# A change to a kernel

A Trainium2 kernel in Tile for eight cores. Each change is traced through the code before it is run; then its result is given, and at the end why.

## The inputs

From the reference program:

~~~python
kernel_name = 'mk_seq_postln_d2_jaxref_r8_f10104'
~~~

The reference program's inputs, by name, type and shape, before any split over the cores:

~~~text
L0_attn_hidden_states: bfloat16 [2, 1024, 256]
L0_attn_Wqkv_w: bfloat16 [4096, 256]
L0_attn_Wqkv_b: bfloat16 [4096]
L0_attn_lambda_q1: bfloat16 [128]
L0_attn_lambda_k1: bfloat16 [128]
L0_attn_lambda_q2: bfloat16 [128]
L0_attn_lambda_k2: bfloat16 [128]
L0_attn_subln_w: bfloat16 [256]
L0_attn_out_w: bfloat16 [256, 2048]
L0_attn_out_b: bfloat16 [256]
L0_ffn_W1: bfloat16 [1024, 256]
L0_ffn_W2: bfloat16 [256, 1024]
L0_ffn_W3: bfloat16 [1024, 256]
L1_attn_Wq: bfloat16 [256, 256]
L1_attn_bq: bfloat16 [256]
L1_attn_Wk: bfloat16 [256, 256]
L1_attn_bk: bfloat16 [256]
L1_attn_Wv: bfloat16 [256, 256]
L1_attn_bv: bfloat16 [256]
L1_attn_Wo: bfloat16 [256, 256]
L1_attn_bo: bfloat16 [256]
L1_ffn_w12: bfloat16 [8, 256, 256]
L1_ffn_w3: bfloat16 [8, 256, 128]
L1_ffn_router_w: bfloat16 [8, 256]
L1_ffn_expert_bias: bfloat16 [8]
L1_ffn_sw1: bfloat16 [1024, 256]
L1_ffn_sw2: bfloat16 [1024, 256]
L1_ffn_sw3: bfloat16 [256, 1024]
~~~

## The kernel

This version passes the check below. Parts that the changes do not touch are left out, as marked.

~~~python
import math
import numpy as np
import concourse.bass as bass
from concourse import mybir
from concourse.libnrt import (
    PhysicalAddress,
    get_dma_mask_from_physical,
    logical_to_physical_core_id,
)
BF = mybir.dt.bfloat16
HF = mybir.dt.float16
F32 = mybir.dt.float32
# ... lines 13 to 15 left out
POOL = mybir.EngineType.Pool
LAMBDA_INIT = 0.8 - 0.6 * math.exp(-0.3)
EPS = 1e-5
# ... lines 19 to 48 left out
def _transfer(pa, mask, sem, src, dst):
    return bass.RemoteDMATransfer(
        dma_engine_mask=mask,
        srcs=[src],
        dsts=[bass.Dst(dst, rid=pa.rid, pnc=pa.pnc, write_sem=sem)],
        alu_op=bass.HOSTGEN_ALU_COPY,
    )
def kernel(tc, ins, outs):
# ... lines 57 to 70 left out
    for hr in range(4):
# ... lines 72 to 74 left out
        for hr in range(4):
# ... lines 76 to 78 left out
    for hr in range(4):
# ... lines 80 to 82 left out
    for hr in range(4):
# ... lines 84 to 90 left out
        for ht in range(4):
# ... lines 92 to 106 left out
    with ExitStack() as es:
        wp = es.enter_context(tc.sbuf_pool(name="wp", bufs=1))
        sm = es.enter_context(tc.sbuf_pool(name="sm", bufs=3))
        wk = es.enter_context(tc.sbuf_pool(name="wk", bufs=2))
# ... lines 111 to 116 left out
        def S_tile():
            return pS.tile([128, 2, 512], F32, name="ps_s", tag="s")
        pool = {}
        def O_tile():
            return pool["o"].tile([128, 512], F32, name="ps_o", tag="o")
# ... lines 122 to 129 left out
        w1T = wp.tile([128, 2, 1024], BF, name="w1T")
        w3T = wp.tile([128, 2, 1024], BF, name="w3T")
        w2T = l0.tile([128, 8, 256], BF, name="w2T")
        sw1T = wp.tile([128, 2, 1024], BF, name="sw1T")
        sw2T = wp.tile([128, 2, 1024], BF, name="sw2T")
        sw3T = wp.tile([128, 8, 256], BF, name="sw3T")
        w12T = wp.tile([128, 2, 2048], BF, name="w12T")
# ... lines 137 to 161 left out
        ident, m0, hadt = (ct[:, 128 * i : 128 * i + 128] for i in range(3))
# ... lines 163 to 182 left out
        for f, t_, n in ((G, wqr, "Wq"), (G, wkr, "Wk"), (D, wvr, "Wv"), (D, wor, "Wo")):
            f(out=t_[:], in_=ins["L1_attn_" + n][:, :].rearrange("(a p) n -> p a n", p=128))
        bqk = wp.tile([128, 6], BF, name="bqk")
        for i, n in enumerate(("bq", "bk", "bv")):
            D(out=bqk[:, 2 * i : 2 * i + 2], in_=ins["L1_attn_" + n][:].rearrange("(a p) -> p a", p=128))
        bo = wp.tile([128, 256], BF, name="bo")
        D(out=bo[:], in_=ins["L1_attn_bo"][:].partition_broadcast(128))
        rwT = wp.tile([128, 2, 8], BF, name="rwT")
        for a in range(2):
            D(out=rwT[:, a, :], in_=ins["L1_ffn_router_w"][:, 128 * a : 128 * a + 128].rearrange("e p -> p e"))
        eb = wp.tile([128, 8], BF, name="eb")
        D(out=eb[:], in_=ins["L1_ffn_expert_bias"][:].partition_broadcast(128))
        onesf = wp.tile([128, 128], F32, name="onesf")
        nc.vector.memset(onesf[:], 1.0)
        warm = wp.tile([128, 512], BF, name="warm")
        nc.vector.memset(warm[:], 0.0)
# ... lines 199 to 213 stand in the diff
            )
            nc.vector.tensor_scalar(out=y[:].bitcast(I32), in0=y[:].bitcast(I32), scalar1=0x5F3759E0, scalar2=None, op0=ALU.add)
            for w in (v, v4):
                q = sm.tile([128, 1], F32, name="rs_q")
                nc.vector.scalar_tensor_tensor(out=q[:], in0=y[:], scalar=w[:], in1=y[:], op0=ALU.mult, op1=ALU.mult)
                z = sm.tile([128, 1], F32, name="rs_y")
# ... lines 220 to 234 stand in the diff
                nc.tensor.transpose(tp[:, e, :], src[:, 128 * e : 128 * e + 128], ident)
            nc.scalar.copy(dst, tp[:])
        vbase = (0, 672, 768, 128)
        v1p = [wp.tile([128, 4, 1408], HF, name=f"v1p{t}") for t in range(2)]
        def v_of(t, kk, h):
            g, r = divmod(h, 4)
            w0 = 160 * g + vbase[r] - 32 * r
            return v1p[t][:, kk, w0 : w0 + 128]
        for t in range(2):
            for kk in range(4):
                (nc.gpsimd if t else nc.vector).memset(v1p[t][:, kk], 0.0)
# ... lines 246 to 251 stand in the diff
        qkvbf = wp.tile([128, 6], F32, name="qkvbf")
        nc.vector.tensor_copy(qkvbf[:], qkvb[:])
        qT = [l0.tile([128, 4, 512], BF, name=f"qT{t}") for t in range(2)]
        kT = [l0.tile([128, 2, 512], BF, name=f"kT{t}") for t in range(2)]
# ... lines 256 to 258 left out
        def evac(dst, src, bcol, on_act):
            if on_act:
                nc.scalar.activation(dst, src, AF.Identity, bias=qkvbf[:, bcol : bcol + 1])
            else:
                nc.vector.tensor_scalar(out=dst, in0=src, scalar1=qkvbf[:, bcol : bcol + 1], scalar2=None, op0=ALU.add)
        def proj_k(qb):
            ps = S_tile()
            for m in range(2):
                for a in range(2):
                    nc.tensor.matmul(ps[:, m, :], lhsT=wkT[:, a, 128 * m : 128 * m + 128], rhs=xT[qb][:, a, :], start=a == 0, stop=a == 1)
            for m in range(2):
                evac(kT[qb][:, m, :], ps[:, m, :], 4 + m, False)
        def proj_q(qb, hp):
            ps = S_tile()
            for m in range(2):
                h = 2 * hp + m
                for a in range(2):
                    nc.tensor.matmul(
                        ps[:, m, :],
                        lhsT=wqT[:, a, 128 * h : 128 * h + 128],
                        rhs=xT[qb][:, a, :].rearrange("p (i j c) -> p i c j", i=4, c=4),
                        start=a == 0,
                        stop=a == 1,
# ... lines 282 to 289 stand in the diff
                    for a in range(2):
                        nc.tensor.matmul(ps[:, m, 0:256], lhsT=xT[qb][:, a, 128 * i : 128 * i + 128], rhs=wvT[:, a, :], start=a == 0, stop=a == 1)
                nc.vector.tensor_tensor(
                    out=va[qb][:, 2 * ih : 2 * ih + 2, 0:256],
                    in0=ps[:, :, 0:256],
                    in1=vb[:].unsqueeze(1).broadcast_to([128, 2, 256]),
                    op=ALU.add,
# ... lines 297 to 304 stand in the diff
                ps = S_tile()
                for m in range(2):
                    nc.tensor.matmul(
                        ps[:, m, c0:512],
                        lhsT=kT[kt // 4][:, m, 128 * (kt % 4) : 128 * (kt % 4) + 128],
                        rhs=qT[qb][:, 2 * hp + m, c0:512],
                        start=True,
                        stop=True,
                    )
                nc.scalar.activation(pt[:, :, c0:512], ps[:, :, c0:512], AF.Exp, scale=scale)
                if 128 * kt >= 512 * qb:
                    nc.vector.tensor_tensor(
                        out=pt[:, :, c0 : c0 + 128],
                        in0=pt[:, :, c0 : c0 + 128],
                        in1=m0.unsqueeze(1).broadcast_to([128, 2, 128]),
                        op=ALU.mult,
                    )
# ... lines 322 to 328 stand in the diff
                om = O_tile()
                o.append(om)
                for kt in range(i + 1):
                    nc.tensor.matmul(
                        om[:, 0:257],
                        lhsT=pts[qb, hp, kt][:, m, col : col + 128],
                        rhs=va[kt // 4][:, kt % 4, 0:257],
                        start=kt == 0,
                        stop=kt == i,
                    )
                nc.vector.reciprocal(rlall[:, i, hp, m : m + 1], om[:, 256:257])
                if m == 1:
                    t2 = sm.tile([128, 256], F32, name="t2")
# ... lines 342 to 356 stand in the diff
        snd = l0.tile([128, 8, 256], HF, name="snd")
        owT = l0.tile([128, 4, 256], HF, name="owT")
        def outproj(i):
            op = pool["x"].tile([128, 256], F32, name="op", tag="x")
# ... lines 361 to 367 stand in the diff
        cur = bA
        steps = []
        for st, h in enumerate((1, 2, 4)):
            sv = (w2T, bA, bB)[st][:].rearrange("p (n two h) d -> p n two h d", two=2, h=h)
            dv = (bA, bB, bA)[st][:].rearrange("p (n two h) d -> p n two h d", two=2, h=h)
            for n in range(8 // (2 * h)):
                for j in range(h):
                    for o_, op in ((0, ALU.add), (1, ALU.subtract)):
                        steps.append((dv[:, n, o_, j], sv[:, n, 0, j], sv[:, n, 1, j], op))
        def butterfly(n):
            for o_, a_, b_, op in steps[:n]:
                nc.gpsimd.tensor_tensor(out=o_, in0=a_, in1=b_, op=op)
            del steps[:n]
# ... lines 381 to 387 stand in the diff
            return es.enter_context(
                tc.collective(replica_groups=GROUPS, shared_outs=[r1[0][:], r1[1][:], G2[0][:], G2[1][:], ev[0][:], ev[1][:]], sems=6)
            )
        def group_send(make):
            for arm in tc.SwitchCoreId([POOL], n=128):
# ... lines 393 to 395 left out
                for pieces in make(me % 4):
                    cc.remote_dma_fused([_transfer(pa, m, sem.sem, src(r % 4), dst) for r, pa, m in tg for sem, src, dst in [pieces]])
        def send_partial(i):
            def make(me):
                yield (
                    cc.sems[i // 4],
                    lambda r: snd[32 * r : 32 * r + 32, i, :],
                    r1[i // 4][32 * (i % 4) : 32 * (i % 4) + 32, me, :],
                )
            group_send(make)
        qkb = wp.tile([128, 2, 4], F32, name="qkb")
        qcb = wp.tile([128, 4, 256], F32, name="qcb")
        wop = wp.tile([128, 4, 256], HF, name="wop")
        bvob = wp.tile([128, 256], F32, name="bvob")
        def l1_constants():
            for par in range(2):
                ps = pool["x"].tile([128, 4], F32, name="ps_b", tag="x")
                nc.tensor.matmul(ps[:], lhsT=cl[:, 128 + 128 * par : 256 + 128 * par], rhs=bqk[:, 0:4], start=True, stop=True)
                nc.vector.tensor_copy(qkb[:, :, par::2], ps[:].rearrange("p (n a) -> p n a", n=2))
                pw = O_tile()
                nc.tensor.matmul(pw[:], lhsT=cl[:, 128 + 128 * par : 256 + 128 * par], rhs=wor[:], start=True, stop=True)
                nc.vector.tensor_copy(wop[:, par::2, :], pw[:].rearrange("p (a n) -> p a n", a=2))
            nc.vector.tensor_scalar(out=qkb[:, 0, :], in0=qkb[:, 0, :], scalar1=0.25, scalar2=None, op0=ALU.mult)
            for ht in range(4):
                nc.gpsimd.tensor_scalar(out=qcb[:, ht, :], in0=cd[:, 256 * ht : 256 * ht + 256], scalar1=qkb[:, 0, ht : ht + 1], scalar2=None, op0=ALU.add)
            bvr = wp.tile([128, 2, 128], BF, name="bvr")
            nc.vector.tensor_copy(bvr[:], bqk[:, 4:6].unsqueeze(2).broadcast_to([128, 2, 128]))
            pb = pool["x"].tile([128, 256], F32, name="ps_bv", tag="x")
            for a in range(2):
                nc.tensor.matmul(pb[:], lhsT=bvr[:, a, :], rhs=wor[:, a, :], start=a == 0, stop=a == 1)
# ... lines 426 to 432 stand in the diff
        P_ = nc.gpsimd
        prep = []
        for t_, s_ in ((wqp, wqr), (wkp, wkr)):
            for a in range(2):
                prep.append((P_.memset, t_[:, a], 0.0))
                prep.append((P_.tensor_copy, t_[:, a, :, 0:16], s_[:, a, :].rearrange("p (h d) -> p h d", d=16)))
        prep.append((P_.tensor_copy, lself[:], cl[:, 0:128]))
        prep.append((P_.tensor_copy, hmf[:], cl[:, 1408:1420]))
        for t in range(2):
            prep.append((lambda o_, a_, b_: P_.tensor_tensor(out=o_, in0=a_, in1=b_, op=ALU.add), xob[:, t, :], xown[:, t, :], outb[:]))
        def l1_prep(n):
            for f, *args in prep[:n]:
                f(*args)
            del prep[:n]
        def lambdas():
            lp = wp.tile([128, 2], F32, name="lp")
            lv = lamt[:].rearrange("p (a b) -> p a b", b=2)
            nc.gpsimd.tensor_tensor(out=lp[:].unsqueeze(2), in0=lv[:, :, 0:1], in1=lv[:, :, 1:2], op=ALU.mult)
            lps = pool["x"].tile([128, 2], F32, name="lps", tag="x")
            nc.tensor.matmul(lps[:], lhsT=onesf[:], rhs=lp[:], start=True, stop=True)
            le = wp.tile([128, 2], F32, name="le")
            nc.scalar.activation(le[:], lps[:], AF.Exp)
            nc.gpsimd.tensor_scalar(out=nlam[:], in0=le[:, 0:1], scalar1=le[:, 1:2], scalar2=LAMBDA_INIT, op0=ALU.subtract, op1=ALU.add)
            subs = wp.tile([128, 2], F32, name="subs")
# ... lines 457 to 548 stand in the diff
        pool["o"] = es.enter_context(tc.psum_pool(name="pO2", bufs=2, reuse_waits="tile"))
        pool["x"] = es.enter_context(tc.psum_pool(name="pX2", bufs=2, reuse_waits="tile"))
        l1 = es.enter_context(tc.sbuf_pool(name="l1", bufs=1, reuse_waits="tile"))
# ... lines 552 to 558 stand in the diff
                        ps[:, 128 * ht : 128 * ht + 128], lhsT=wqp[:, a, 4 * ht : 4 * ht + 4, :], rhs=x2T[t][:, a, :], start=a == 0, stop=a == 1
                    )
            q2 = l1.tile([128, 4, 128], HF, name="q2", bufs=2)
            nc.vector.scalar_tensor_tensor(
                out=q2[:], in0=ps[:].rearrange("p (h j) -> p h j", h=4), scalar=0.25, in1=qcb[:, :, 128 * t : 128 * t + 128], op0=ALU.mult, op1=ALU.add
            )
            for hr in range(4):
                nc.vector.tensor_scalar(out=q2m[t][:, hr], in0=q2[:], scalar1=hmf[:, hr : hr + 1], scalar2=None, op0=ALU.mult)
        def l1_kv(t):
            G3 = l1.tile([128, 2, 512], HF, name="G3", bufs=2)
            for a in range(2):
                (nc.vector.tensor_copy if a else nc.gpsimd.tensor_copy)(
                    G3[:, a, :].rearrange("p (k r j) -> p r k j", r=4, j=32),
# ... lines 572 to 578 stand in the diff
                    out=k1[t][:, ht, :], in0=ps[:, :], scalar=qkb[:, 1, ht : ht + 1], in1=kc[:, 512 * t : 512 * t + 512], op0=ALU.add, op1=ALU.add
                )
            for kp in range(2):
                ps = S_tile()
                for j in range(2):
                    kt = 2 * kp + j
                    for a in range(2):
                        nc.tensor.matmul(ps[:, j, 0:256], lhsT=G3[:, a, 128 * kt : 128 * kt + 128], rhs=wvr[:, a, :], start=a == 0, stop=a == 1)
                for r in range(4):
                    src = ps[:, :, 0:256].rearrange("p j (g r d) -> p j g r d", r=4, d=16)[:, :, :, r, :]
                    dst = v1p[t][:, 2 * kp : 2 * kp + 2, vbase[r] : vbase[r] + 640].rearrange("p j (g w) -> p j g w", w=160)[:, :, :, 0:16]
# ... lines 590 to 596 stand in the diff
            nc.vector.tensor_tensor(out=dst, in0=dst, in1=m, op=ALU.mult)
        def l1_score(ps, t, kh, h, base):
            ht, hr = divmod(h, 4)
            for kk in range(4):
                lo = 32 * kk if kh == t else 0
                c0 = base + (starts[kk] if kh == t else 128 * kk)
                nc.tensor.matmul(
                    ps[:, c0 : c0 + 128 - lo], lhsT=k1[kh][:, ht, 128 * kk : 128 * kk + 128], rhs=q2m[t][:, hr, ht, lo:128], start=True, stop=kh != t or h >= STEEP
                )
                if kh == t and h < STEEP:
                    nc.tensor.matmul(ps[:, c0 : c0 + 32], lhsT=ident, rhs=cd[:, 1344:1376], start=False, stop=True)
        def l1_pv(ot, t, kh, h, pt, base, first, last):
            hr = h % 4
            for kk in range(4):
                lo = 32 * kk if kh == t else 0
                c0 = base + (starts[kk] if kh == t else 128 * kk)
                nc.tensor.matmul(
# ... lines 614 to 666 stand in the diff
            for a in range(2):
                nc.tensor.matmul(pl[:], lhsT=x3T[t][:, a, :], rhs=rwT[:, a, :], start=a == 0, stop=a == 1)
            sc = sm.tile([128, 8], F32, name="sc")
            nc.scalar.activation(sc[:], pl[:], AF.Tanh, scale=0.5)
            nc.vector.tensor_scalar(out=sc[:], in0=sc[:], scalar1=0.5, scalar2=0.5, op0=ALU.mult, op1=ALU.add)
            se = sm.tile([128, 8], F32, name="se")
            nc.vector.tensor_tensor(out=se[:], in0=sc[:], in1=eb[:], op=ALU.add)
            mx = sm.tile([128, 8], F32, name="mx")
            mi = sm.tile([128, 8], mybir.dt.uint32, name="mi")
            nc.vector.max_with_indices(out_max=mx[:], out_indices=mi[:], in_=se[:])
            mf = sm.tile([128, 8], F32, name="mf")
            nc.vector.tensor_copy(mf[:], mi[:])
            k0 = sm.tile([128, 8], F32, name="k0")
            nc.vector.scalar_tensor_tensor(out=k0[:], in0=hmf[:, 4:12], scalar=mf[:, 0:1], in1=sc[:], op0=ALU.is_equal, op1=ALU.mult)
            k1_ = sm.tile([128, 8], F32, name="k1_")
            nc.vector.scalar_tensor_tensor(out=k1_[:], in0=hmf[:, 4:12], scalar=mf[:, 1:2], in1=sc[:], op0=ALU.is_equal, op1=ALU.mult)
            nc.vector.tensor_tensor(out=k0[:], in0=k0[:], in1=k1_[:], op=ALU.add)
            su = sm.tile([128, 1], F32, name="su")
            nc.vector.reduce_sum(su[:], k0[:], axis=AX.X)
            nc.vector.tensor_scalar(out=su[:], in0=su[:], scalar1=1e-9, scalar2=None, op0=ALU.add)
# ... lines 687 to 737 stand in the diff
~~~

## The check

Each version is built for the chip and then run in the instruction-level simulator with its race detector on. The run must end, and the outputs must be finite and agree with the reference within bounds. A version can fail by a data race, a semaphore race, a deadlock, NaN or inf, wrong values, a read of memory that it has not written, or a refusal by the build. The simulator fills memory that was never written with NaN and refuses most reads of bytes that still belong to an earlier tile. Tile gives a tile its slot at its first write; tiles of one tag take their slots in the order in which the code first writes them, while other ready work may be reordered; a deadlock over slots is found when the kernel is built.

## Change 1, to the kernel above

~~~diff
--- before.py
+++ after.py
@@ -199,15 +199,17 @@
         wps = S_tile()
         for _ in range(9):
             nc.tensor.matmul(wps[:, 0, :], lhsT=warm[:, 0:128], rhs=warm[:], start=True, stop=True)
+        nhalf = wp.tile([128, 1], F32, name="nhalf")
+        nc.vector.memset(nhalf[:], -0.5)
         epst = wp.tile([128, 1], F32, name="epst")
         nc.vector.memset(epst[:], EPS)
         nc.scalar.preload_act_table_set("natural_log_exp_and_others")
         I32 = mybir.dt.int32
-        def rsqrt_eps(var):
+        def rsqrt_eps(var, eps, mul=1.0):
             v = sm.tile([128, 1], F32, name="rs_v")
-            nc.vector.tensor_scalar(out=v[:], in0=var, scalar1=16.0, scalar2=16.0 * EPS, op0=ALU.mult, op1=ALU.add)
+            nc.vector.tensor_scalar(out=v[:], in0=var, scalar1=16.0 * mul, scalar2=16.0 * eps, op0=ALU.mult, op1=ALU.add)
             v4 = sm.tile([128, 1], F32, name="rs_v4")
-            nc.vector.tensor_scalar(out=v4[:], in0=var, scalar1=4.0, scalar2=4.0 * EPS, op0=ALU.mult, op1=ALU.add)
+            nc.vector.tensor_scalar(out=v4[:], in0=var, scalar1=4.0 * mul, scalar2=4.0 * eps, op0=ALU.mult, op1=ALU.add)
             y = sm.tile([128, 1], F32, name="rs_y")
             nc.vector.tensor_scalar(
                 out=y[:].bitcast(I32), in0=v[:].bitcast(I32), scalar1=1, scalar2=-1, op0=ALU.logical_shift_right, op1=ALU.bitwise_xor
@@ -220,15 +222,20 @@
                 nc.vector.scalar_tensor_tensor(out=z[:], in0=q[:], scalar=3.0, in1=y[:], op0=ALU.subtract, op1=ALU.mult)
                 y = z
             return y
-        def layernorm(dst, src_ps, resid):
-            y = sm.tile([128, 256], F32, name="ln_y")
-            nc.vector.tensor_tensor(out=y[:], in0=src_ps, in1=resid, op=ALU.add)
+        def layernorm(dst, ps, mul=1.0, on_pool=True):
             st = sm.tile([128, 6], F32, name="ln_st")
-            nc.vector.bn_stats(out=st[:], in_=y[:])
+            nc.vector.bn_stats(out=st[:], in_=ps)
             mv = sm.tile([128, 2], F32, name="ln_mv")
             nc.vector.bn_aggr(out=mv[:], in_=st[:])
-            rs = rsqrt_eps(mv[:, 1:2])
-            nc.vector.tensor_scalar(out=dst, in0=y[:], scalar1=mv[:, 0:1], scalar2=rs[:], op0=ALU.subtract, op1=ALU.mult)
+            eps = EPS / mul**2
+            if on_pool:
+                v = sm.tile([128, 1], F32, name="ln_v")
+                nc.vector.tensor_scalar(out=v[:], in0=mv[:, 1:2], scalar1=eps, scalar2=None, op0=ALU.add)
+                rs = sm.tile([128, 1], F32, name="ln_rs")
+                nc.gpsimd.tensor_tensor(out=rs[:], in0=v[:], in1=nhalf[:], op=ALU.pow)
+            else:
+                rs = rsqrt_eps(mv[:, 1:2], eps)
+            nc.vector.tensor_scalar(out=dst, in0=ps, scalar1=mv[:, 0:1], scalar2=rs[:], op0=ALU.subtract, op1=ALU.mult)
         def transposed(src, dst):
             tp = pool["x"].tile([128, 2, 128], HF, name="tp", tag="x")
             for e in range(2):
@@ -246,6 +253,8 @@
             for b0 in vbase:
                 ones = v1p[t][:, :, b0 : b0 + 640].rearrange("p k (g w) -> p k g w", w=160)[:, :, :, 16:17]
                 (nc.gpsimd if t else nc.vector).memset(ones, 1.0)
+        ident2 = wp.tile([128, 128], HF, name="ident2")
+        nc.vector.tensor_scalar(out=ident2[:], in0=ident, scalar1=2.0, scalar2=None, op0=ALU.mult)
         r1 = [wp.tile([128, 4, 256], HF, name=f"r1{t}") for t in range(2)]
         G2 = [wp.tile([128, 4, 2, 128], HF, name=f"G2{t}") for t in range(2)]
         ev = [wp.tile([128, 8, 256], BF, name=f"ev{t}") for t in range(2)]
@@ -282,8 +291,8 @@
                     )
             for m in range(2):
                 evac(qT[qb][:, 2 * hp + m, :], ps[:, m, :], 2 * hp + m, m == 0)
-        def proj_v(qb):
-            for ih in range(2):
+        def proj_v(qb, ihs):
+            for ih in ihs:
                 ps = S_tile()
                 for m in range(2):
                     i = 2 * ih + m
@@ -297,8 +306,8 @@
                 )
         scale = 128**-0.5
         pts = {}
-        def scores(qb, hp):
-            for kt in range(4 * qb + 4):
+        def score(qb, hp, kts):
+            for kt in kts:
                 c0 = max(0, 128 * kt - 512 * qb)
                 pt = l0.tile([128, 2, 512], BF, name="pt", bufs=14)
                 pts[qb, hp, kt] = pt
@@ -322,7 +331,8 @@
         nlam = wp.tile([128, 1], F32, name="nlam")
         rlall = wp.tile([128, 8, 2, 2], F32, name="rlall")
         oTs = {}
-        def pv(i, hp):
+        ods, obs = {}, {}
+        def pvA(i, hp):
             qb, col = i // 4, 128 * (i % 4)
             o = []
             for m in (1, 0):
@@ -342,15 +352,24 @@
                     nc.vector.tensor_scalar(out=t2[:], in0=om[:, 0:256], scalar1=rlall[:, i, hp, 1:2], scalar2=nlam[:], op0=ALU.mult, op1=ALU.mult)
             od = sm.tile([128, 256], F32, name="od")
             nc.vector.scalar_tensor_tensor(out=od[:], in0=o[1][:, 0:256], scalar=rlall[:, i, hp, 0:1], in1=t2[:], op0=ALU.mult, op1=ALU.subtract)
+            ods[i, hp] = od
+        def pvB(i, hp):
+            od = ods.pop((i, hp))
             sq = sm.tile([128, 256], BF, name="sq")
             ss = sm.tile([128, 1], F32, name="ss")
             nc.scalar.activation(sq[:], od[:], AF.Square, accum_out=ss[:])
             rr = sm.tile([128, 1], F32, name="rr")
-            lg = sm.tile([128, 1], F32, name="lg")
-            nc.scalar.activation(lg[:], ss[:], AF.Ln, scale=1.0 / 256, bias=epst[:])
-            nc.scalar.activation(rr[:], lg[:], AF.Exp, scale=-0.5)
+            if i >= 4 and hp:
+                rr = rsqrt_eps(ss[:], EPS, 1.0 / 256)
+            else:
+                lg = sm.tile([128, 1], F32, name="lg")
+                nc.scalar.activation(lg[:], ss[:], AF.Ln, scale=1.0 / 256, bias=epst[:])
+                nc.scalar.activation(rr[:], lg[:], AF.Exp, scale=-0.5)
             ob = sm.tile([128, 256], HF, name="ob")
             nc.vector.tensor_scalar(out=ob[:], in0=od[:], scalar1=rr[:], scalar2=None, op0=ALU.mult)
+            obs[i, hp] = ob
+        def pvC(i, hp):
+            ob = obs.pop((i, hp))
             if (i, 0) not in oTs:
                 oTs[i, 0] = l0.tile([128, 4, 128], HF, name="oTs", bufs=5)
             transposed(ob, oTs[i, 0][:, 2 * hp : 2 * hp + 2, :])
@@ -361,7 +380,7 @@
             for e in range(4):
                 nc.tensor.matmul(op[:], lhsT=oTs[i, 0][:, e, :], rhs=owT[:, e, :], start=e == 0, stop=e == 3)
             nc.vector.tensor_copy(snd[:, i, :], op[:])
-        es.enter_context(tc.manual_schedule(engines={POOL}))
+        es.enter_context(tc.manual_schedule(engines={POOL, mybir.EngineType.PE, mybir.EngineType.Activation}))
         bA = l0.tile([128, 8, 256], HF, name="bA")
         bB = l0.tile([128, 8, 256], HF, name="bB")
         w2h = wp.tile([128, 8, 256], HF, name="w2h")
@@ -381,7 +400,7 @@
         def fold_w2(a):
             ps = O_tile()
             nc.tensor.matmul(ps[:], lhsT=hadt, rhs=cur[:, 2 * a : 2 * a + 2, :], start=True, stop=True)
-            nc.scalar.activation(w2h[:, 2 * a : 2 * a + 2, :], ps[:].rearrange("p (a b) -> p a b", a=2), AF.Copy, scale=1.0 / 32)
+            nc.scalar.activation(w2h[:, 2 * a : 2 * a + 2, :], ps[:].rearrange("p (a b) -> p a b", a=2), AF.Copy, scale=1.0 / 64)
         def enter():
             for n_, t_ in enumerate((xT[0], xT[1], wkT, wqT, wvT, outwT, w1T, w3T, w2T, sw1T, sw2T, sw3T, w12T, we3T)):
                 nc.gpsimd.tensor_copy(r1[0][0:1, 0, n_ : n_ + 1], t_[0:1, 0, 0:1])
@@ -426,7 +445,7 @@
             nc.vector.tensor_tensor(out=bvob[:], in0=pb[:], in1=bo[:], op=ALU.add)
         wqp = wp.tile([128, 2, 16, 32], BF, name="wqp")
         wkp = wp.tile([128, 2, 16, 32], BF, name="wkp")
-        xob = wp.tile([128, 2, 256], F32, name="xob")
+        xob = wp.tile([128, 2, 256], HF, name="xob")
         lself = wp.tile([128, 128], F32, name="lself")
         hmf = wp.tile([128, 12], F32, name="hmf")
         kc = cl[:, 384:1408]
@@ -457,92 +476,171 @@
             nc.gpsimd.tensor_scalar(out=subs[:], in0=subw[:], scalar1=1.0 - LAMBDA_INIT, scalar2=None, op0=ALU.mult)
             for c in range(4):
                 nc.gpsimd.tensor_scalar(out=owT[:, c, :], in0=outwT[:, c, :], scalar1=subs[:, c % 2 : c % 2 + 1], scalar2=None, op0=ALU.mult)
-        proj_k(0)
-        proj_q(0, 0)
-        scores(0, 0)
-        proj_v(0)
-        proj_q(0, 1)
-        scores(0, 1)
-        lambdas()
-        for i in range(4):
-            pv(i, 0)
-        proj_k(1)
-        proj_q(1, 0)
-        proj_q(1, 1)
-        proj_v(1)
-        butterfly(24)
-        l1_prep(12)
-        for i in range(4):
-            pv(i, 1)
-            outproj(i)
-        scores(1, 0)
-        for i in range(4, 8):
-            pv(i, 0)
-        cc = enter()
-        for i in range(4):
-            send_partial(i)
-        cc.wait_inc(cc.sems[0], 64, acquire=[r1[0][:]], expected_ns=3500)
-        scores(1, 1)
-        for a in range(4):
-            fold_w2(a)
-        l1_constants()
         last = {}
         x2b = [None, None]
         x2T = [None, None]
-        def ffn_round(h_out, gw, uw, xin, comb_ps=None):
+        def ffn_round(h_out, gw, uw, xin, cw=None):
             ps = S_tile()
             for n, w in ((0, gw), (1, uw)):
                 for j in range(4):
                     for a in range(2):
                         nc.tensor.matmul(ps[:, n, 128 * j : 128 * j + 128], lhsT=w(j, a), rhs=xin[:, a, :], start=a == 0, stop=a == 1)
+            th = wk.tile([128, 512], F32, name="th")
+            nc.scalar.activation(th[:], ps[:, 0, :], AF.Tanh, scale=0.5)
             sg = wk.tile([128, 512], HF, name="sg")
-            last["silu"] = nc.scalar.activation(sg[:], ps[:, 0, :], AF.Silu).ins
-            if comb_ps is not None:
-                nc.vector.tensor_tensor(out=sg[:], in0=comb_ps[:], in1=sg[:], op=ALU.mult)
+            nc.vector.scalar_tensor_tensor(out=sg[:], in0=th[:], scalar=1.0, in1=ps[:, 0, :], op0=ALU.add, op1=ALU.mult)
+            if cw is not None:
+                nc.vector.tensor_tensor(out=sg[:], in0=sg[:], in1=cw, op=ALU.mult)
             nc.vector.tensor_tensor(out=h_out.rearrange("p j t -> p (j t)"), in0=ps[:, 1, :], in1=sg[:], op=ALU.mult)
-        def ffn0(t):
+        x1, x1T, hT, x2 = {}, {}, {}, {}
+        def ffn0_norm(t):
             ps = pool["x"].tile([128, 256], F32, name="ps_r", tag="x")
+            nc.tensor.matmul(ps[:], lhsT=ident, rhs=xob[:, t, :], start=True, stop=False)
             for s in range(4):
-                nc.tensor.matmul(ps[:], lhsT=ident, rhs=r1[t][:, s, :], start=s == 0, stop=s == 3)
-            x1 = wk.tile([128, 256], HF, name="x1")
-            layernorm(x1[:], ps[:], xob[:, t, :])
-            x1T = wk.tile([128, 2, 128], HF, name="x1T")
-            transposed(x1, x1T[:])
-            hT = wk.tile([128, 8, 128], HF, name="hT")
-            for k in range(2):
-                ffn_round(
-                    hT[:, 4 * k : 4 * k + 4, :],
-                    lambda j, a: w1T[:, a, 512 * k + 128 * j : 512 * k + 128 * j + 128],
-                    lambda j, a: w3T[:, a, 512 * k + 128 * j : 512 * k + 128 * j + 128],
-                    x1T,
-                )
+                nc.tensor.matmul(ps[:], lhsT=ident, rhs=r1[t][:, s, :], start=False, stop=s == 3)
+            x1[t] = wk.tile([128, 256], HF, name="x1")
+            layernorm(x1[t][:], ps[:], on_pool=t == 1)
+        def ffn0_turn(t):
+            x1T[t] = wk.tile([128, 2, 128], HF, name="x1T")
+            transposed(x1[t], x1T[t][:])
+            hT[t] = wk.tile([128, 8, 128], HF, name="hT")
+        def ffn0_round(t, k):
+            ffn_round(
+                hT[t][:, 4 * k : 4 * k + 4, :],
+                lambda j, a: w1T[:, a, 512 * k + 128 * j : 512 * k + 128 * j + 128],
+                lambda j, a: w3T[:, a, 512 * k + 128 * j : 512 * k + 128 * j + 128],
+                x1T[t],
+            )
+        def ffn0_down(t):
             ps = pool["x"].tile([128, 256], F32, name="ps_r", tag="x")
+            nc.tensor.matmul(ps[:], lhsT=ident, rhs=x1[t][:], start=True, stop=False)
             for j in range(8):
-                nc.tensor.matmul(ps[:], lhsT=hT[:, j, :], rhs=w2h[:, j, :], start=j == 0, stop=j == 7)
-            x2 = wk.tile([128, 256], HF, name="x2")
-            layernorm(x2[:], ps[:], x1[:])
+                nc.tensor.matmul(ps[:], lhsT=hT[t][:, j, :], rhs=w2h[:, j, :], start=False, stop=j == 7)
+            x2[t] = wk.tile([128, 256], HF, name="x2")
+            layernorm(x2[t][:], ps[:], on_pool=t == 1)
+        def ffn0_x2T(t):
             x2T[t] = wp.tile([128, 2, 128], HF, name=f"x2T{t}")
-            transposed(x2, x2T[t][:])
-            return x2
+            transposed(x2[t], x2T[t][:])
         def share(t):
-            x2b[t] = wp.tile([128, 256], F32, name=f"x2b{t}")
+            x2b[t] = wp.tile([128, 256], HF, name=f"x2b{t}")
             nc.gpsimd.tensor_tensor(out=x2b[t][:], in0=x2[t][:], in1=bvob[:], op=ALU.add)
             def make(me):
                 yield (cc.sems[2 + t], lambda r: x2T[t][:], G2[t][:, me, :, :])
             group_send(make)
             cc.wait_inc(cc.sems[2 + t], 16, acquire=[G2[t][:]], expected_ns=3500)
-        x2 = [None, None]
-        pv(4, 1)
+        proj_k(0)
+        proj_q(0, 0)
+        score(0, 0, [0])
+        proj_q(0, 1)
+        score(0, 0, [1])
+        proj_v(0, [0])
+        score(0, 0, [2])
+        proj_v(0, [1])
+        score(0, 0, [3])
+        score(0, 1, [0])
+        pvA(0, 0)
+        score(0, 1, [1])
+        pvA(1, 0)
+        lambdas()
+        score(0, 1, [2])
+        pvB(0, 0)
+        pvA(2, 0)
+        score(0, 1, [3])
+        pvC(0, 0)
+        pvB(1, 0)
+        pvA(3, 0)
+        proj_k(1)
+        pvC(1, 0)
+        pvB(2, 0)
+        pvA(0, 1)
+        proj_q(1, 0)
+        pvC(2, 0)
+        pvB(3, 0)
+        pvA(1, 1)
+        score(1, 0, [0])
+        pvC(3, 0)
+        pvB(0, 1)
+        proj_v(1, [0])
+        pvA(2, 1)
+        score(1, 0, [1])
+        pvC(0, 1)
+        pvB(1, 1)
+        proj_v(1, [1])
+        pvA(3, 1)
+        score(1, 0, [2])
+        outproj(0)
+        pvC(1, 1)
+        pvB(2, 1)
+        score(1, 0, [3])
+        outproj(1)
+        pvC(2, 1)
+        pvB(3, 1)
+        score(1, 0, [4])
+        proj_q(1, 1)
+        outproj(2)
+        pvC(3, 1)
+        pvA(4, 0)
+        score(1, 0, [5])
+        outproj(3)
+        l1_prep(12)
+        cc = enter()
+        for i in range(4):
+            send_partial(i)
+        cc.wait_inc(cc.sems[0], 64, acquire=[r1[0][:]])
+        butterfly(24)
+        score(1, 0, [6])
+        pvB(4, 0)
+        pvA(5, 0)
+        score(1, 0, [7])
+        score(1, 1, [0])
+        pvC(4, 0)
+        pvB(5, 0)
+        pvA(6, 0)
+        score(1, 1, [1])
+        score(1, 1, [2])
+        pvC(5, 0)
+        pvB(6, 0)
+        pvA(7, 0)
+        score(1, 1, [3])
+        score(1, 1, [4])
+        pvC(6, 0)
+        pvB(7, 0)
+        pvA(4, 1)
+        score(1, 1, [5])
+        pvC(7, 0)
+        pvA(5, 1)
+        score(1, 1, [6])
+        pvB(4, 1)
+        ffn0_norm(0)
+        score(1, 1, [7])
+        pvC(4, 1)
+        pvB(5, 1)
+        pvA(6, 1)
+        fold_w2(0)
+        fold_w2(1)
         outproj(4)
-        pv(5, 1)
+        send_partial(4)
+        pvC(5, 1)
+        pvB(6, 1)
+        ffn0_turn(0)
+        pvA(7, 1)
+        fold_w2(2)
+        fold_w2(3)
         outproj(5)
-        x2[0] = ffn0(0)
-        for i in range(4, 8):
-            if i > 5:
-                pv(i, 1)
-                outproj(i)
-            send_partial(i)
-        cc.wait_inc(cc.sems[1], 64, acquire=[r1[1][:]], expected_ns=3500)
+        send_partial(5)
+        pvC(6, 1)
+        pvB(7, 1)
+        ffn0_round(0, 0)
+        outproj(6)
+        send_partial(6)
+        pvC(7, 1)
+        ffn0_round(0, 1)
+        outproj(7)
+        send_partial(7)
+        cc.wait_inc(cc.sems[1], 64, acquire=[r1[1][:]])
+        ffn0_down(0)
+        l1_constants()
+        ffn0_x2T(0)
         share(0)
         l0_psum.close()
         l0_stack.close()
@@ -552,7 +650,7 @@
         q2m = [l1.tile([128, 4, 4, 128], HF, name=f"q2m{t}") for t in range(2)]
         k1 = [l1.tile([128, 4, 512], HF, name=f"k1{t}") for t in range(2)]
         def l1_q(t):
-            ps = O_tile()
+            ps = pool["x"].tile([128, 512], F32, name="ps_q", tag="x")
             for ht in range(4):
                 for a in range(2):
                     nc.tensor.matmul(
@@ -572,7 +670,7 @@
                     G2[t][:, :, a, :].rearrange("p r (k j) -> p r k j", j=32),
                 )
             for ht in range(4):
-                ps = O_tile() if ht % 2 else S_tile()[:, 0, :]
+                ps = S_tile()[:, 0, :]
                 for a in range(2):
                     nc.tensor.matmul(ps[:, :], lhsT=wkp[:, a, 4 * ht : 4 * ht + 4, :], rhs=G3[:, a, :], start=a == 0, stop=a == 1)
                 nc.vector.scalar_tensor_tensor(
@@ -590,7 +688,7 @@
                     nc.scalar.copy(dst, src)
         starts = (0, 128, 224, 288)
         mk1 = cd[:, 1024:1344]
-        onT = [l1.tile([128, 4, 128], HF, name=f"onT{t}") for t in range(2)]
+        onT = [[l1.tile([128, 2, 128], HF, name=f"onT{t}{g}") for g in range(2)] for t in range(2)]
         rcall = [l1.tile([128, 4, 128], F32, name=f"rcall{t}") for t in range(2)]
         def masked(dst, n):
             m = mk1 if n == 1 else mk1.unsqueeze(1).broadcast_to([128, n, 320])
@@ -614,53 +712,53 @@
                     ot[:, lo:128],
                     lhsT=v_of(kh, kk, h),
                     rhs=pt[:, c0 : c0 + 128 - lo],
-                    start=first and hr == 0 and kk == 0,
+                    start=False,
                     stop=last and hr == 3 and kk == 3,
                     skip_group_check=True,
                 )
-        def l1_norm(ot, t, ht):
-            osb = l1.tile([128, 128], F32, name="osb", bufs=2)
-            nc.scalar.copy(osb[:], ot[:, 0:128])
-            pl = pool["x"].tile([128, 128], F32, name="ps_l", tag="x")
+        def l1_norm(ot, t, g):
+            osb = l1.tile([128, 256], F32, name="osb", bufs=2)
+            nc.scalar.copy(osb[:], ot[:, 0:256])
+            pl = pool["x"].tile([128, 256], F32, name="ps_l", tag="x")
             nc.tensor.matmul(pl[:], lhsT=lself[:], rhs=osb[:], start=True, stop=True)
-            nc.vector.reciprocal(rcall[t][:, ht, :], pl[:])
-            nc.vector.tensor_tensor(out=onT[t][:, ht, :], in0=osb[:], in1=rcall[t][:, ht, :], op=ALU.mult)
-        def attend0():
-            for ht in range(4):
-                ot = O_tile()
-                for hh in range(2):
-                    h0 = 4 * ht + 2 * hh
-                    ps = S_tile()
-                    for n in range(2):
-                        l1_score(ps[:, n, :], 0, 0, h0 + n, 0)
-                    pt = l1.tile([128, 2, 320], BF, name="p10", bufs=3)
-                    nc.scalar.activation(pt[:], ps[:, :, 0:320], AF.Exp)
-                    masked(pt[:], 2)
-                    for n in range(2):
-                        l1_pv(ot, 0, 0, h0 + n, pt[:, n, :], 0, True, True)
-                l1_norm(ot, 0, ht)
-        def attend1():
-            for ht in range(4):
-                ot = O_tile()
-                for hr in range(4):
-                    h = 4 * ht + hr
-                    ps = S_tile()
-                    l1_score(ps[:, 0, :], 1, 0, h, 0)
-                    l1_score(ps[:, 1, :], 1, 1, h, 0)
-                    pt = l1.tile([128, 832], BF, name="p11", bufs=3)
-                    last["exp"] = nc.scalar.activation(pt[:], ps[:].rearrange("p n c -> p (n c)")[:, 0:832], AF.Exp).ins
-                    masked(pt[:, 512:832], 1)
-                    l1_pv(ot, 1, 0, h, pt, 0, True, False)
-                    l1_pv(ot, 1, 1, h, pt, 512, False, True)
-                l1_norm(ot, 1, ht)
+            rc = rcall[t][:, 2 * g : 2 * g + 2, :].rearrange("p h j -> p (h j)")
+            nc.vector.reciprocal(rc, pl[:])
+            nc.vector.tensor_tensor(out=onT[t][g][:].rearrange("p h j -> p (h j)"), in0=osb[:], in1=rc, op=ALU.mult)
+        def attend(t, kh, ots, first, last, pairs=range(8)):
+            w = 320 if kh == t else 512
+            def weigh(hh, pt):
+                g, ht = hh // 4, hh // 2
+                for n in range(2):
+                    l1_pv(ots[g][:, 128 * (ht % 2) : 128 * (ht % 2) + 128], t, kh, 2 * hh + n, pt[:, n, :], 0, first, last)
+                if last and hh % 4 == 3:
+                    l1_norm(ots[g], t, g)
+            prev = None
+            for hh in pairs:
+                g, ht = hh // 4, hh // 2
+                if first and hh % 4 == 0:
+                    ots.append(O_tile())
+                    nc.tensor.matmul(ots[g][:, 0:256], lhsT=warm[:, 0:128], rhs=warm[:, 0:256], start=True, stop=False, skip_group_check=True)
+                ps = S_tile()
+                for n in range(2):
+                    l1_score(ps[:, n, :], t, kh, 2 * hh + n, 0)
+                pt = l1.tile([128, 2, 512], BF, name="p1", bufs=4)
+                nc.scalar.activation(pt[:, :, 0:w], ps[:, :, 0:w], AF.Exp)
+                if kh == t:
+                    masked(pt[:, :, 0:320], 2)
+                if prev:
+                    weigh(*prev)
+                prev = (hh, pt)
+            weigh(*prev)
         x3 = [l1.tile([128, 256], HF, name=f"x3{t}") for t in range(2)]
         x3T = [l1.tile([128, 2, 128], HF, name=f"x3T{t}") for t in range(2)]
         cb = [l1.tile([128, 8], HF, name=f"cb{t}") for t in range(2)]
         def l1_out(t):
             ps = pool["x"].tile([128, 256], F32, name="ps_r", tag="x")
+            nc.tensor.matmul(ps[:], lhsT=ident, rhs=x2b[t][:], start=True, stop=False)
             for ht in range(4):
-                nc.tensor.matmul(ps[:], lhsT=onT[t][:, ht, :], rhs=wop[:, ht, :], start=ht == 0, stop=ht == 3)
-            layernorm(x3[t][:], ps[:], x2b[t][:])
+                nc.tensor.matmul(ps[:], lhsT=onT[t][ht // 2][:, ht % 2, :], rhs=wop[:, ht, :], start=False, stop=ht == 3)
+            layernorm(x3[t][:], ps[:])
+        def l1_turn(t):
             transposed(x3[t], x3T[t][:])
         def router(t):
             pl = pool["x"].tile([128, 8], F32, name="ps_rt", tag="x")
@@ -687,51 +785,73 @@
             nc.vector.reciprocal(su[:], su[:])
             nc.vector.tensor_scalar(out=cb[t][:], in0=k0[:], scalar1=su[:], scalar2=None, op0=ALU.mult)
         h1 = [l1.tile([128, 16, 128], HF, name=f"h1{t}") for t in range(2)]
-        def ffn1(t):
-            for k in range(2):
-                ffn_round(
-                    h1[t][:, 4 * k : 4 * k + 4, :],
-                    lambda j, a: sw1T[:, a, 512 * k + 128 * j : 512 * k + 128 * j + 128],
-                    lambda j, a: sw2T[:, a, 512 * k + 128 * j : 512 * k + 128 * j + 128],
-                    x3T[t],
-                )
-            cbb = l1.tile([128, 8, 128], HF, name="cbb", bufs=2)
-            nc.gpsimd.tensor_copy(cbb[:], cb[t][:].unsqueeze(2).broadcast_to([128, 8, 128]))
-            for k in range(2):
-                cps = O_tile()
-                for j in range(4):
-                    nc.tensor.matmul(cps[:, 128 * j : 128 * j + 128], lhsT=cbb[:, 4 * k + j, :], rhs=ident, start=True, stop=True)
-                ffn_round(
-                    h1[t][:, 8 + 4 * k : 12 + 4 * k, :],
-                    lambda j, a: w12T[:, a, 1024 * k + 256 * j : 1024 * k + 256 * j + 128],
-                    lambda j, a: w12T[:, a, 1024 * k + 256 * j + 128 : 1024 * k + 256 * j + 256],
-                    x3T[t],
-                    cps,
-                )
+        def ffn1_shared(t, k):
+            ffn_round(
+                h1[t][:, 4 * k : 4 * k + 4, :],
+                lambda j, a: sw1T[:, a, 512 * k + 128 * j : 512 * k + 128 * j + 128],
+                lambda j, a: sw2T[:, a, 512 * k + 128 * j : 512 * k + 128 * j + 128],
+                x3T[t],
+            )
+        cbb = {}
+        def ffn1_routed(t, k):
+            if k == 0:
+                cbb[t] = l1.tile([128, 8, 128], HF, name="cbb", bufs=2)
+                nc.gpsimd.tensor_copy(cbb[t][:], cb[t][:].unsqueeze(2).broadcast_to([128, 8, 128]))
+            cps = O_tile()
+            for j in range(4):
+                nc.tensor.matmul(cps[:, 128 * j : 128 * j + 128], lhsT=cbb[t][:, 4 * k + j, :], rhs=ident, start=True, stop=True)
+            cws = l1.tile([128, 512], HF, name="cws", bufs=2)
+            nc.scalar.copy(cws[:], cps[:])
+            ffn_round(
+                h1[t][:, 8 + 4 * k : 12 + 4 * k, :],
+                lambda j, a: w12T[:, a, 1024 * k + 256 * j : 1024 * k + 256 * j + 128],
+                lambda j, a: w12T[:, a, 1024 * k + 256 * j + 128 : 1024 * k + 256 * j + 256],
+                x3T[t],
+                cws[:],
+            )
+        def ffn1_down(t):
             py = O_tile()
+            nc.tensor.matmul(py[:, 0:256], lhsT=ident2[:], rhs=x3[t][:], start=True, stop=False)
             for j in range(16):
                 rhs = sw3T[:, j, :] if j < 8 else we3T[:, 0, 256 * (j - 8) : 256 * (j - 8) + 256]
-                nc.tensor.matmul(py[:, 0:256], lhsT=h1[t][:, j, :], rhs=rhs, start=j == 0, stop=j == 15)
+                nc.tensor.matmul(py[:, 0:256], lhsT=h1[t][:, j, :], rhs=rhs, start=False, stop=j == 15)
             fin = wp.tile([128, 256], BF, name=f"fin{t}")
-            layernorm(fin[:], py[:, 0:256], x3[t][:])
+            layernorm(fin[:], py[:, 0:256], mul=0.5)
             inc = cc.remote_dma_broadcast_einops(ev[t][:], fin[:], remote_sem=cc.sems[4 + t], repeat="R p d -> S p R d")
             cc.wait_inc(cc.sems[4 + t], inc, acquire=[ev[t][:]])
             for b in range(2):
                 ovw = out[b, 512 * t : 512 * t + 512, :].rearrange("(j c) d -> j (c d)", c=4)
                 nc.sync.dma_start(out=ovw, in_=ev[t][:, 4 * b : 4 * b + 4, :].rearrange("j c d -> j (c d)"))
+        ot0, ot1 = [], []
+        ffn0_norm(1)
         l1_q(0)
-        x2[1] = ffn0(1)
+        ffn0_turn(1)
+        l1_kv(0)
+        ffn0_round(1, 0)
+        ffn0_round(1, 1)
+        attend(0, 0, ot0, True, True, range(0, 4))
+        ffn0_down(1)
+        attend(0, 0, ot0, True, True, range(4, 8))
+        ffn0_x2T(1)
         share(1)
-        l1_kv(0)
-        with tc.issue_after(last["silu"]):
-            attend0()
+        l1_q(1)
+        attend(1, 0, ot1, True, False, range(0, 4))
         l1_out(0)
+        attend(1, 0, ot1, True, False, range(4, 8))
+        l1_turn(0)
+        l1_kv(1)
         router(0)
-        l1_q(1)
-        l1_kv(1)
-        attend1()
-        with tc.issue_after(last["exp"]):
-            l1_out(1)
-            router(1)
-            ffn1(0)
-            ffn1(1)
+        attend(1, 1, ot1, False, True)
+        ffn1_shared(0, 0)
+        l1_out(1)
+        ffn1_shared(0, 1)
+        ffn1_routed(0, 0)
+        l1_turn(1)
+        router(1)
+        ffn1_routed(0, 1)
+        ffn1_shared(1, 0)
+        ffn1_down(0)
+        ffn1_shared(1, 1)
+        ffn1_routed(1, 0)
+        ffn1_routed(1, 1)
+        ffn1_down(1)
~~~

### Trace

1. Hunks in order, no judgement.
 - Warm-up: new `nhalf` [128,1] F32, memset to -0.5. `rsqrt_eps` gains `eps` and `mul`.
 - `layernorm`: reads PSUM directly, without `ln_y`; either a Pool `pow` through `ln_v` and `ln_rs`, or `rsqrt_eps`.
 - `ident2` [128,128] HF, twice the identity.
 - `proj_v` takes `ihs`; `scores` becomes `score(qb, hp, kts)`; `pt` keeps 14 slots.
 - `pv` splits into `pvA` (PV matmuls, `t2`, `od`), `pvB` (RMS factor, `ob`) and `pvC` (transposes into `oTs`).
 - `manual_schedule` now covers Pool, PE and Activation.
 - `fold_w2` scale becomes 1/64; `xob` becomes HF.
 - The main sequence is rewritten; silu goes through tanh; ffn0 is split in parts; `x2b` is HF.
 - Layer 1: `l1_q` uses tag x; `onT` is split by pair; `attend` keeps two heads' groups per O tile, with a zero matmul first; the `p1` tag has 4 slots.
 - ffn1 is split; `cws` is added; the last residual enters through `ident2`; the tail order is new.

2. `layernorm` operands. `bn_stats(in_=ps)` and the closing `tensor_scalar(in0=ps, ...)` each take one PSUM tensor, with scalars in SBUF. `gpsimd.tensor_tensor(out=rs, in0=v, in1=nhalf, op=ALU.pow)` touches only SBUF, so the ban on GpSimd in PSUM is kept. `nhalf` is written at the warm-up, before any caller. The Trainium skill does not say whether Pool has `pow`; that stays unproved.

3. Scaling of silu. `sg = (th + 1) * gate` with `th = tanh(gate/2)` is 2·silu(gate). In layer 0, the 1/64 in `fold_w2` against 1/32 removes the 2. In layer 1, `py` starts as `ident2` times x3, so py = 2(x3 + y). `mul=0.5` gives eps = EPS/0.25 = 4·EPS, and var(py) = 4·var, so (py - mean)/sqrt(4var + 4EPS) is the wanted value. In `pvB`, `rsqrt_eps(ss, EPS, 1/256)` forms 16(ss/256 + EPS) and 4(ss/256 + EPS). The arithmetic agrees.

4. `pt` slots. Tiles 1-4 are (0,0,0..3), 5-8 are (0,1,0..3), 9-14 are (1,0,0..5). Tile 15, (1,0,6), needs the slot of (0,0,0), last read in `pvA(3,0)`, which stands far earlier. Tile 19, (1,1,2), needs (0,1,0), last read in `pvA(3,1)`, before `score(1, 0, [2])`. Tile 23, (1,1,6), needs (1,0,0), last read in `pvA(7,0)`, before `score(1,1,[3])`. No wait here points forwards.

5. `od` and `ob`, three slots each. Start: pvA(0,0), pvA(1,0), pvB(0,0), pvA(2,0): at most two `od` are open. Middle: pvA(3,1) stands after pvB(1,1), again two. End: pvA(4,1), pvA(5,1), pvB(4,1), pvB(5,1), pvA(6,1): at most two. `ob` is popped by `pvC` with at most two open. Slots suffice.

6. Readers of the moved calls: does each `pvA` have its pts and va? `pvA(0,0)` needs pts (0,0,0) and va[0] row 0; `score(0, 0, [0])` and `proj_v(0, [0])` precede it. `pvA(4,0)` needs (1,0,0..4), and `score(1, 0, [4])` precedes. `pvA(7,1)` needs (1,1,0..7), and `score(1, 1, [7])` precedes. The matmul operands are in place.

7. The other operand of `pvA`: who writes `nlam`? The order now reads `score(0, 1, [0])`, `pvA(0, 0)`, `score(0, 1, [1])`, `pvA(1, 0)`, `lambdas()`. Inside `pvA` the loop `for m in (1, 0)` begins with m = 1, and there stands `nc.vector.tensor_scalar(out=t2[:], in0=om[:, 0:256], scalar1=rlall[:, i, hp, 1:2], scalar2=nlam[:], ...)`. So `pvA(0,0)` reads `nlam` on its first trip.
 `nlam = wp.tile([128, 1], F32, name="nlam")` is created just above `pvA`, with no memset. Its one writer in print is `nc.gpsimd.tensor_scalar(out=nlam[:], in0=le[:, 0:1], ...)` inside `lambdas()`. Nothing from its creation to the first call writes it: the code in between is printed, and the calls before `pvA(0,0)` are `proj_k`, `proj_q`, `score` and `proj_v`, none of which names it.

8. Could reordering rescue it? Vector is not in the manual schedule, yet dependences follow the order in which the code traces accesses. The read in `pvA(0,0)` has no earlier write to depend on; the write in `lambdas()` comes after it and is ordered behind the read as a write after a read. The same holds for `pvA(1,0)`. In the removed sequence `lambdas()` stood ahead of the first `pv(i, 0)`, so that order was lost with the move. `pvA(2,0)` onwards read a written `nlam`. `owT`, also filled in `lambdas()`, is first read in `outproj(0)`, later, so only `nlam` is affected.

9. Remaining moved reads, briefly. `prep` has 8 + 2 + 2 = 12 entries, so `l1_prep(12)` fills `xob` and `hmf` before `ffn0_norm(0)`. `butterfly(24)` covers 3 stages of 8 steps before `fold_w2(0)`. `bvob` and `wop` come from `l1_constants()`, before `share(0)`. `cc` exists before the first send.

10. Layer 1 banks. `ot1` holds both pO2 slots from `attend(1, 0, ...)` until the norms of `attend(1, 1, ...)`; between them `l1_q(1)`, `l1_kv(1)`, `l1_out(0)`, `l1_turn(0)` and `router(0)` use only tags s and x. The next O use, `ffn1_routed(0, 0)`, follows. `attend` clears 256 columns with a zero matmul at `start=True`, then every PV has `start=False`, so sums go onto zeros with the bits set; the second head quarter in the bank starts nothing and clears nothing.

11. `p1` for kh == t: exp writes columns 0:320; the PV reads 0:128, 128:224, 224:288, 288:320, all inside. `pt` at width 512 for `attend(1,0)` is fully written.

12. Weighing. One fault is certain on every schedule: `pvA(0,0)` and `pvA(1,0)` take `nlam` as a scalar before anything writes it. It comes early in layer 0, ahead of any collective or layer 1 code. Were the value let through, NaN would spread into `t2` and `od`, but the read itself is met first. The Pool `pow` is only an unproved point. The forecast is a failure by a read of memory never written.

Verdict before the run: it reads memory that it has not written, or goes out of bounds (chance of passing: 4 in 100).

### Result

The version read memory that it had not written, or went out of bounds.

~~~text
concourse.bass_interp.WorkerFailure: Worker process crashed during simulation: 1 (exit code 1), 2 (exit code 1), 3 (exit code 1), 4 (exit code 1), 5 (exit code 1), 6 (exit code 1), 7 (exit code 1), 8 (exit code 1)
Worker 1 raised RuntimeError: Attempt to read data for sbuf tensor nlam_243 (id: 57) accessed memory that's uninitialized
(The other workers' errors are in this exception's `raised`, and on stderr.)
~~~

## Trying a fix

Steps 7 and 8 found this fault: `nlam_243` in worker 1's message is the `nlam` that `pvA(0, 0)` and `pvA(1, 0)` read ahead of `lambdas()`. The repair must supply the real value first, so the call moves up; a memset would give wrong numbers.

~~~diff
--- before.py
+++ after.py
@@ -539,8 +539,8 @@
         score(0, 0, [3])
         score(0, 1, [0])
+        lambdas()
         pvA(0, 0)
         score(0, 1, [1])
         pvA(1, 0)
-        lambdas()
         score(0, 1, [2])
         pvB(0, 0)
~~~

With `lambdas()` traced before `pvA(0, 0)`, every read of `nlam` depends on its Pool write, and `subs` and `owT` only come earlier. The chain Pool, PE, Activation, Pool needs nothing from a later call, so the fixed orders of the three engines form no cycle. The `lps` tile takes its tag x slot before any transpose. The main risk is a second fault in the long rewritten part, which the early stop hid. Chance of passing: 77 in 100.

The patched version passed the check.

The run confirms the moved call: with `lambdas()` ahead of `pvA(0, 0)` the patched version passes in the simulator; it was not run on a chip. The patch cures the fault, since the real value is written before its first read. It gives up only the place of `lambdas()` behind the first two `pvA` calls. The try rests in part on left-out lines: the loads of `lamt`, `subw` and `outwT`, which `lambdas()` reads, are not printed. The three calls that `lambdas()` now precedes write none of these tiles. The other hunks passed together; none was tested alone.

## Why change 1 failed

A value must be written before its first read in the traced order, because dependences follow that order. The rule comes from the check, which refuses a read of unwritten memory. Before the change, `lambdas()` stood ahead of the first `pv(i, 0)`, and that order alone protected the read.

By the code, a chip would scale the m = 1 PV results of the 128-query blocks 0 and 1, head pair 0, by whatever SBUF held there, hence likely wrong outputs (not run).

The trace in hindsight. The forecast was right, with the right cause; step 7 decided it by asking who writes `nlam` before the first `pvA`, and step 8 closed the reordering escape. Three statements need correcting. Step 7: "the code in between is printed"; lines 393 to 395, inside `group_send`, are left out, though `group_send` is not called before `pvA(0, 0)`. Step 10 places `l1_q(1)` "between them"; it stands before `attend(1, 0, ot1, True, False, range(0, 4))`. Step 10 also says that `ot1` "holds both pO2 slots" from `attend(1, 0, ...)`; the call with `range(0, 4)` takes one O tile, and the second comes with `range(4, 8)`. The tags that the step names are still right. The doubt in step 2 about `pow` on Pool is settled for the build and simulator by the patched version, which keeps that line; for the chip it is not run.

To carry over. When a change interleaves a kernel's calls anew, list for each moved call every tile it reads, scalar operands included, and find that tile's write earlier in the traced order.
